# A change to a kernel

A Trainium2 kernel in raw Bass. Each change is traced through the code before it is run; then its result is given, and at the end why.

## The inputs

From the reference program:

~~~python
kernel_name = 'mk_gnn_resnorm_d2_gnn_r32_786f76'
~~~

The reference program's inputs, by name, type and shape:

~~~text
x: float32 [3125, 160]
src: int32 [103125]
dst: int32 [103125]
edge_attr_10: float32 [103125, 10]
edge_attr_4: float32 [103125, 4]
edge_attr_64: float32 [103125, 64]
node_vec1: float32 [3125, 1]
node_vec1_n2: float32 [3125, 1]
node_vec1_n3: float32 [3125, 1]
L0_gnn_lin1_ws: float32 [64, 64]
L0_gnn_lin1_wv: float32 [32, 32]
L0_gnn_fc_w1: float32 [64, 64]
L0_gnn_fc_w2: float32 [64, 224]
L0_gnn_sc_ws: float32 [64, 96]
L0_gnn_sc_wv: float32 [32, 32]
L0_gnn_lin2_ws: float32 [96, 96]
L0_gnn_lin2_wv: float32 [128, 32]
L1_gnn_Ws_sc_a: float32 [64, 64]
L1_gnn_Wv_sc_a: float32 [32, 32]
L1_gnn_Ws_sc_c: float32 [64, 64]
L1_gnn_Wv_sc_c: float32 [32, 32]
L1_gnn_Ws_l1_a: float32 [64, 64]
L1_gnn_Wv_l1_a: float32 [32, 32]
L1_gnn_Ws_l1_c: float32 [64, 64]
L1_gnn_Wv_l1_c: float32 [32, 32]
L1_gnn_W_fc1: float32 [10, 100]
L1_gnn_W_fc2: float32 [100, 192]
L1_gnn_Ws_l2_a: float32 [96, 96]
L1_gnn_Wv_l2_a: float32 [96, 96]
L1_gnn_Ws_l2_c: float32 [96, 96]
L1_gnn_Wv_l2_c: float32 [96, 96]
L1_gnn_Ws_l3: float32 [96, 64]
L1_gnn_Wv_l3: float32 [96, 32]
~~~

## The kernel

This version passes the check below. Parts that the changes do not touch are left out, as marked.

~~~python
import math
from contextlib import ExitStack
import concourse.bass as bass
from concourse import mybir
from concourse.alu_op_type import AluOpType as ALU
F32 = mybir.dt.float32
I32 = mybir.dt.int32
ACT = mybir.ActivationFunctionType
AX = mybir.AxisListType
P = 128
TILE = 128
GROUP = 2 * TILE
Q = 4
ITER = Q * GROUP
PAIR = 2 * GROUP
WIN = 32
NB = 5
S, V = 64, 32
D = S + 3 * V
EPS = 1e-5
INV_SQRT = lambda d: 1.0 / float(d) ** 0.5
class Layer:
    def __init__(self, vector_products, hidden, chunks):
        self.k = vector_products
        self.wn = 2 * S + V * self.k
        self.hidden = hidden
# ... lines 27 to 40 stand in the diff
    L0 = Layer(3, 64, [(S, P, slice(1, 4), 0), (S + P, P, slice(1, 4), 3), (S + 2 * P, 96, slice(0, 1), 6),
# ... lines 42 to 51 stand in the diff
        def sem(name):
            return ctx.enter_context(nc.semaphore(name))
        acc = sb("acc", [P, n_pad * U0])
        attr = sb("attr", [P, n_tiles, 4])
        rel = sb("rel", [P, n_pairs, 4])
        first = sb("first", [P, n_pairs], I32)
        flag = sb("flag", [P, 8], I32)
# ... lines 59 to 73 stand in the diff
        idx = sb("idx", [P, 2, 2 * Q], I32)
        prod = sb("prod", [P, Q, 2, L0.pn])
        rows = sb("rows", [P, Q, 2, D])
        hot = sb("hot", [P, 2, 4, WIN])
        whot = sb("whot", [P, 2, 4, WIN, 4])
        stage = sb("stage", [P, 2, U0 * P])
        xs = sb("xs", [S, NB, P])[:]
        xv = sb("xv", [96, NB, P])[:]
        xs_flat, xv_flat = (a.rearrange("p t n -> p (t n)") for a in (xs, xv))
# ... lines 83 to 90 stand in the diff
        tv = sb("tv", [96, NB, 2, P])[:]
        h_out = sb("h_out", [P, NB, D])[:]
        base = sb("base", [P, NB, D])[:]
        gates = sb("gates", [P, NB, 96])
        coef = sb("coef", [P, n_steps, 3, NB])
# ... lines 96 to 101 stand in the diff
        pre_ps = ps[:, 0:NB * 256].rearrange("p (t c) -> p t c", t=NB)
        turned = ps[:, 3 * 512:3 * 512 + NB * 3 * P].rearrange("p (t k c) -> p t k c", t=NB, k=3)
        LIN_BANKS = (7, 0, 1, 2, 7)
# ... lines 105 to 111 stand in the diff
        first_spread = sem("first_spread")
        setup_step = sem("setup_step")
        far_found = sem("far_found")
# ... lines 115 to 127 stand in the diff
        n1_lin, n1_lin_used, n1_stored = sem("n1_lin"), sem("n1_lin_used"), sem("n1_stored")
        n2_in, n2_staged, n2_tile, n2_scaled = sem("n2_in"), sem("n2_staged"), sem("n2_tile"), sem("n2_scaled")
        n2_summed, n2_out, n2_stored = sem("n2_summed"), sem("n2_out"), sem("n2_stored")
        var_ready = [sem("n1_var"), sem("n2_var")]
        std_ready = [sem("n1_std"), sem("n2_std")]
        chain = [sem("n1_chain"), sem("n2_chain")]
        passed = sem("passed")
        block = ctx.enter_context(nc.Block())
        def wait(eng, s, value):
            if not isinstance(value, int) or value > 0:
                eng.wait_ge(s, value)
        def hold(eng, s, value):
# ... lines 140 to 150 stand in the diff
            end = count - 1 if peel_last else count
            if end > first:
                with eng.Fori(first, end) as i:
                    body(i)
            if peel_last:
                body(count - 1)
        def spread(ap, axis, n):
            ap = ap.unsqueeze(axis)
# ... lines 159 to 201 stand in the diff
            (r1[96:128, R1S + 256:R1S + 384], comp[64:96, 0:128]),
            (r1[0:32, R1S + 384:R1S + 512], comp[64:96, 0:128]),
            (r1[0:64, R1W:R1W + 64], comp[0:64, 128:192]),
        ]
        for k in range(3):
# ... lines 207 to 213 stand in the diff
        first_f = setup[0:1, 3 * n_tiles:3 * n_tiles + n_pairs]
        o = 3 * n_tiles + n_pairs
        far_max = setup[:, o:o + 1]
        far_row = setup[0:1, o + 1:o + 2]
# ... lines 218 to 234 stand in the diff
            (r0[:, R0B:R0C].rearrange("p (k m c) -> p k m c", k=3, m=2)[:, :, 1], c0 * INV_SQRT(128)),
            (r0[:, R0C:R0D], c0 * INV_SQRT(128)), (r0[:, R0D:R0D + 96], c0 * INV_SQRT(96)),
# ... lines 237 to 243 stand in the diff
            ap = ap[bass.ds(j, 1)]
            return ap.rearrange("o p c -> (o p) c" if len(ap.shape) == 3 else "o p t c -> (o p) t c")
        def step_rows(dram):
            return dram.rearrange("(j t p) c -> j p t c", t=NB, p=P)
        def coef_of(table, j, m):
# ... lines 249 to 262 stand in the diff
            link(dve.tensor_reduce(stat[:, 0], z, AX.X, ALU.add))
            link(dve.tensor_scalar(stat[:, 1], stat[:, 0], 1.0 / D, None, ALU.mult))
            link(dve.tensor_tensor(z, z, spread(stat[:, 1], 2, D), ALU.subtract))
            link(dve.tensor_tensor(scratch, z, z, ALU.mult))
# ... lines 267 to 269 left out
        def deviation(act, l, j):
            act.wait_ge(var_ready[l], j + 1)
            act.activation(stat[:, 1], stat[:, 2], ACT.Sqrt, bias=eps[:], scale=1.0 / D).then_inc(std_ready[l], 1)
        class Link:
            def __init__(self, eng, s, start):
                self.eng, self.s, self.start, self.n = eng, s, start, 0
            def __call__(self, ins_):
                self.n += 1
                ins_.then_inc(self.s, 1)
                self.eng.wait_ge(self.s, self.start + self.n)
        class Edge:
            def __init__(self, n):
                self.loaded = sem(f"e{n}_loaded")
                self.mixed = sem(f"e{n}_mixed")
                self.hidden = sem(f"e{n}_hidden")
                self.weights = sem(f"e{n}_weights")
                self.index = [sem(f"e{n}_index{p}") for p in range(2)]
                self.rows = [sem(f"e{n}_rows{q}") for q in range(Q)]
                self.hot = sem(f"e{n}_hot")
                self.whot = sem(f"e{n}_whot")
                self.prod = sem(f"e{n}_prod")
# ... lines 291 to 295 left out
        def edge_loads(sp, l):
            e = edge[l]
            used = P if l == 0 else 10
            cols = ITER // 2 if l == 0 else ITER
            def nodes(i, par):
                sp.dma_start(idx[:, par], at(ins["src"], i)).then_inc(e.index[par], 16)
            def features(i):
                s = at(edge_feats[l], i)
                if l == 0:
                    sp.dma_start(edge_in[:, 0:512], s).then_inc(e.loaded, 16)
                else:
                    sp.dma_start(edge_in[0:10, 0:512], s[0]).then_inc(e.loaded, 16)
                    sp.dma_start(edge_in[32:42, 0:512], s[1]).then_inc(e.loaded, 16)
            def body(i, par):
                hold(sp, e.mixed, i)
                features(i)
                for q in range(Q):
                    hold(sp, e.rows[q], 32 * i)
                nodes(i + 1, par)
# ... lines 315 to 323 left out
        def edge_gathers(pool, l):
            e = edge[l]
            def body(i, par):
                hold(pool, e.index[par], 8 * i + 16 - 8 * par)
                for q in range(Q):
                    hold(pool, e.prod, i * Q + q - Q + 1)
                    for h in range(2):
                        pool.indirect_dma_start(
# ... lines 332 to 338 stand in the diff
            scale = INV_SQRT(64) if l == 0 else 1.0
            def body(i):
                act.wait_ge(e.mixed, i + 1)
                for q in range(Q):
                    wait(act, e.weights, (i - 1) * Q + q + 1)
                    act.activation(hidden[:, q * wide:(q + 1) * wide], hid_ps[:, q * wide:(q + 1) * wide], ACT.Silu,
                                   scale=scale).then_inc(e.hidden, 1)
# ... lines 346 to 349 left out
        def edge_tensor(pe, l, layer, general):
# ... lines 351 to 353 left out
            def mix(i):
                pe.wait_ge(e.loaded, loads * i + loads)
                wait(pe, e.hidden, Q * i)
                if l == 0:
                    pe.matmul(bank[0], w1_0[:], edge_in[:, 0:512], start=True, stop=True).then_inc(e.mixed, 1)
# ... lines 359 to 362 left out
            def radial(i, q):
                pe.wait_ge(e.hidden, i * Q + q + 1)
                wait(pe, e.prod, i * Q + q - 1)
                w = weights_of(q)
                for h in range(2):
                    if l == 0:
                        r = slice(64 * h, 64 * h + 64)
                        mm = pe.matmul(w[:, h, 0:layer.wn], hidden[r, q * P:(q + 1) * P], w2_0[r], start=True,
                                       stop=True)
                    else:
                        c = (2 * q + h) * P
                        mm = pe.matmul(w[:, h, 0:layer.wn], hidden[:, c:c + P], w2_1[:], start=True, stop=True)
                mm.then_inc(e.weights, 1)
            def sums(q, slot):
                o = bank[4 + slot][:, 0:WIN * layer.units].rearrange("p (n u) -> p n u", u=layer.units)
                for h in range(2):
                    t = 2 * (q % 2) + h
                    for m, (c, size, attrs, u) in enumerate(layer.chunks):
                        count = len(range(4)[attrs])
                        mm = pe.matmul(o[0:size, :, u:u + count], prod[:, q, h, c:c + size],
                                       whot[:, slot, t, :, attrs], start=(t == 0 and m == 0),
                                       stop=(t == 3 and m == len(layer.chunks) - 1), skip_group_check=True)
                mm.then_inc(e.agg, 1)
            def lagged(i, q):
# ... lines 387 to 390 left out
                if m % 2 == 0:
                    pe.wait_ge(e.whot, (i * Q + q - lag - m) // 2 + m // 2 + 1 if isinstance(i, int)
                               else i * 2 + (q - lag + 1) // 2 + 1)
                    w = (n // 2 - 1) if isinstance(i, int) else i * 2 + (q - lag) // 2 - 1
                    wait(pe, e.added, w)
                pe.wait_ge(e.prod, n + 1)
                sums(m, m // 2)
            def body(i, last=False):
                for q in range(Q):
                    radial(i, q)
                    if q == 1 and not last:
                        mix(i + 1)
                    if not general:
                        lagged(i, q)
                    elif q % 2 == 1:
                        w = i * 2 + q // 2
                        hold(pe, e.prod, i * Q + q + 1)
                        with pe.Fori(0, n_win) as v:
                            pe.wait_ge(e.whot, w * n_win + v + 1)
                            sums(q - 1, 0)
                            sums(q, 0)
# ... lines 412 to 418 left out
        def edge_vector(dve, l, layer, general):
            e = edge[l]
            U = layer.units
            def weighted_hot(w, slot, hot_slot, count, nodes):
# ... lines 423 to 425 left out
                dve.wait_ge(e.hot, count + 1)
                a = attr[:, 4 * w:4 * w + 4] if isinstance(w, int) else attr[:, bass.ds(w * 4, 4)]
                dve.tensor_tensor(whot[:, slot], spread(hot[:, hot_slot], 3, 4), spread(a, 2, WIN),
                                  ALU.mult).then_inc(e.whot, 1)
            def products(i, q):
                dve.wait_ge(e.rows[q], 32 * i + 32)
                dve.wait_ge(e.weights, i * Q + q + 1)
# ... lines 433 to 441 left out
                ins_.then_inc(e.prod, 1)
            def add(w, slot):
# ... lines 444 to 446 left out
                wait(dve, e.added, w)
                a = acc[:, bass.ds(offset, WIN * U)]
                dve.tensor_tensor(a, a, bank[4 + slot][:, 0:WIN * U], ALU.add).then_inc(e.added, 1)
            def body(i):
                for slot in range(2):
                    w = i * 2 + slot
                    if not general:
                        wait(dve, e.agg, i * Q + 2 * slot - 2)
                        weighted_hot(w, slot, slot, w, iota[:])
                        products(i, 2 * slot)
                        if not isinstance(i, int) or i > 0:
                            add(w - 2, slot)
                        products(i, 2 * slot + 1)
                        continue
                    products(i, 2 * slot)
                    products(i, 2 * slot + 1)
                    dve.tensor_copy(window[:], iota[:]).then_inc(e.window, 1)
                    hold(dve, e.window, w * (n_win + 1) + 1)
                    with dve.Fori(0, n_win) as v:
                        count = w * n_win + v
                        weighted_hot(w, 0, 0, count, window[:])
                        dve.wait_ge(e.agg, count * 2 + 2)
                        a = acc[:, bass.ds(v * (WIN * U), WIN * U)]
                        dve.tensor_tensor(a, a, bank[4][:, 0:WIN * U], ALU.add).then_inc(e.added, 1)
                        dve.wait_ge(e.added, count + 1)
                        dve.tensor_scalar(window[:], window[:], float(WIN), None, ALU.add).then_inc(e.window, 1)
                        dve.wait_ge(e.window, w * (n_win + 1) + v + 2)
            dve.memset(ps[:, 4 * 512:6 * 512], 0.0).then_inc(banks_cleared, 1)
            looped(dve, n_iter, body, first=2)
            if not general:
                for slot in range(2):
                    add(n_pairs - 2 + slot, slot)
                dve.wait_ge(e.added, n_pairs)
            dve.sem_inc(edges_done[l], 1)
# ... lines 481 to 508 stand in the diff
                sp.dma_start(xv_flat, at(ins["xv"], j)).then_inc(n1_in, 16)
            def load_rows1(j):
                sp.dma_start(x_rows, at(step_rows(ins["x_rows"]), j)).then_inc(n1_x_rows, 16)
            def store1(j):
                hold(sp, n1_lin_used, NB * j + NB)
                sp.dma_start(at(step_rows(h_dram[1]), j), h_out).then_inc(n1_stored, 16)
# ... lines 515 to 526 stand in the diff
            def load2(j):
                sp.dma_start(x_rows, at(step_rows(base_dram), j)).then_inc(n2_in, 16)
            def store2(j):
                hold(sp, n2_out, 2 * j + 2)
                sp.dma_start(at(step_rows(out), j), h_out).then_inc(n2_stored, 16)
            load2(0)
            with sp.Fori(1, n_steps) as j:
                hold(sp, n2_summed, j)
                load2(j)
                store2(j - 1)
            store2(n_steps - 1)
# ... lines 538 to 561 stand in the diff
            def turned_to_sbuf(j):
# ... lines 563 to 586 stand in the diff
            with eng.If(far_flag < 1):
                edges(eng, l, layer, False)
            with eng.Else():
                edges(eng, l, layer, True)
        @block.tensor
        def _(pe):
            pe.wait_ge(first_cast, 2)
            pe.matmul(first_bc, ones, first_f, start=True, stop=True).then_inc(first_spread, 1)
            pe.wait_ge(far_found, 1)
            pe.wait_ge(loaded, 16 * len(tables))
# ... lines 597 to 621 stand in the diff
                    pe.wait_ge(n1_staged, j * NB + t + 1)
                    pe.matmul(o[:, 0:96], xs[:, t], self0[0:S, 0:96], start=True, stop=False)
                    pe.matmul(o[:, 96:192], xv[:, t], self0[0:96, 96:192], start=False, stop=False,
                              skip_group_check=True)
                    for u in range(3):
                        pe.matmul(o[:, 96:192], unit(L0, t, u), r0[:, R0A + 96 * u:R0A + 96 * u + 96], start=False,
# ... lines 628 to 634 left out
                    pe.matmul(o[:, 0:96], unit(L0, t, 7)[0:S], r0[0:S, R0D:R0D + 96], start=False,
                              stop=True).then_inc(n1_tile, 1)
            def turn(j):
                pe.wait_ge(n1_x1, j + 1)
                for t in range(NB):
                    pe.transpose(turned[0:96, t, 1], zz_v[:, t, 0], ident[:])
                    pe.transpose(turned[0:96, t, 2], zz_v[:, t, 1], ident[:])
                    mm = pe.transpose(turned[:, t, 0], zz[:, t, 0:2 * S], ident[:])
                mm.then_inc(n1_turned, 1)
            def linears(j, scaled):
                pe.wait_ge(n1_copied, 2 * j + 2)
                for t in range(NB):
                    if t == 1:
                        pe.wait_ge(n1_scaled, scaled)
# ... lines 649 to 663 left out
                tile_sums(j, range(NB - 1, NB))
                linears(j - 1, j + 1)
            turn(n_steps - 1)
# ... lines 667 to 672 stand in the diff
                    pe.wait_ge(n2_staged, j * NB + t + 1)
                    o = bank[t][:, 0:2 * D].rearrange("p (m c) -> p m c", m=2)
                    for m, (u, k) in enumerate(((5, S), (0, P), (1, P), (4, 32))):
                        pe.matmul(o[:, :, 0:S], unit(L1, t, u)[0:k], r1[0:k, R1S + 128 * m:R1S + 128 * m + 128],
                                  start=(m == 0), stop=(m == 3))
                    pe.matmul(o[:, :, S:D], unit(L1, t, 3), r1[:, R1V:R1V + 192], start=True, stop=False)
                    for k in range(3):
                        mm = pe.matmul(o[:, :, S + V * k:S + V * k + V], unit(L1, t, k)[0:S], r1[0:S, R1W:R1W + 64],
                                       start=False, stop=(k == 2))
                    mm.then_inc(n2_tile, 1)
# ... lines 683 to 692 stand in the diff
            link(dve.tensor_copy(dst_f, dst_i))
            for m in range(2):
                dve.tensor_tensor(am[:, :, m], coef[:, :, m], coef[:, :, 2], ALU.mult)
            dve.wait_ge(first_spread, 1)
            link(dve.tensor_tensor(rel[:], dst_f.rearrange("p (w t) -> p w t", t=4), spread(first_bc, 2, 4),
# ... lines 698 to 703 left out
            link(dve.tensor_reduce(far_row, bank[6][0:1, 0:P], AX.X, ALU.max))
            link(dve.tensor_scalar(flag_f, far_row, (middle + 0.5) ** 2, None, ALU.is_gt))
            dve.tensor_copy(flag[0:1, 0:1], flag_f).then_inc(flag_ready, 1)
            dve.wait_ge(flag_spread, 1)
# ... lines 708 to 714 stand in the diff
            for tile, factor in signed:
# ... lines 716 to 735 stand in the diff
                dve.wait_ge(n1_tile, NB * j + NB)
                dve.tensor_tensor(pre, pre_ps[:, :, 0:192], spread(coef_of(coef, j, 0), 2, 192),
                                  ALU.mult).then_inc(n1_scaled, 1)
            def gated(j):
# ... lines 740 to 751 left out
                dve.tensor_tensor(zz_s, spread(z[:, :, 0:S], 2, 2), spread(ac, 3, S), ALU.mult)
                dve.tensor_tensor(zz_v, spread(z[:, :, S:D], 2, 2), spread(ac, 3, D - S), ALU.mult).then_inc(n1_x1, 1)
                assert link.n == LINKS1, link.n
            def collect(j):
                for t in range(NB):
                    dve.wait_ge(n1_lin, j * NB + t + 1)
                    o = bank[LIN_BANKS[t]]
                    dve.tensor_copy(h_out[:, t], o[:, 0:D])
                    dve.tensor_tensor(base[:, t], o[:, D:2 * D], z[:, t], ALU.add).then_inc(n1_lin_used, 1)
            scale(0)
            gated(0)
            with dve.Fori(1, n_steps) as j:
                scale(j)
                collect(j - 1)
                dve.wait_ge(n1_lin_used, NB * j)
# ... lines 767 to 773 stand in the diff
                dve.wait_ge(n2_tile, NB * j + NB)
                wait(dve, n2_out, 2 * j)
                o = ps[:, 0:NB * 512].rearrange("p (t c) -> p t c", t=NB)
                dve.tensor_tensor(z, o[:, :, 0:D], spread(coef_of(am, j, 0), 2, D), ALU.mult).then_inc(n2_scaled, 1)
                dve.tensor_tensor(scratch, o[:, :, D:2 * D], spread(coef_of(am, j, 1), 2, D),
                                  ALU.mult).then_inc(n2_scaled, 1)
# ... lines 780 to 785 left out
                wait(dve, n2_stored, 16 * j)
                dve.tensor_tensor(h_out[:, :, 0:S], z[:, :, 0:S], spread(stat[:, 0], 2, S),
                                  ALU.mult).then_inc(n2_out, 1)
                dve.tensor_tensor(h_out[:, :, S:D].rearrange("p t (c i) -> p t i c", i=3),
                                  z[:, :, S:D].rearrange("p t (i c) -> p t i c", i=3),
# ... lines 791 to 796 stand in the diff
    from concourse.bass_utils import run_bass_kernel_spmd
    x, src, dst = np.asarray(x), np.asarray(src), np.asarray(dst)
# ... lines 799 to 805 stand in the diff
        return np.pad(a, [(0, rows - a.shape[0])] + [(0, 0)] * (a.ndim - 1), **kw)
    def by_tile(a):
        return np.ascontiguousarray(np.moveaxis(a.reshape(-1, TILE, *a.shape[1:]), 0, 1))
    xp = pad(x, n_pad)
    x_rows = np.concatenate([xp[:, :S], xp[:, S:].reshape(n_pad, V, 3).transpose(0, 2, 1).reshape(n_pad, 3 * V)], 1)
    turned = x_rows.reshape(n_steps, NB * P, D).transpose(0, 2, 1)
    coef = np.concatenate([pad(a, n_pad) for a in (node_vec1, node_vec1_n2, node_vec1_n3)], 1)
    dst_p = pad(dst, e_pad, mode="edge")
    e64 = pad(edge_attr_64, e_pad).reshape(n_iter, Q, 2, TILE, 64)
    arrays = {
# ... lines 816 to 818 left out
        "src": pad(src, e_pad).reshape(n_iter, 2 * Q, TILE).transpose(0, 2, 1),
        "dst": by_tile(dst_p), "first": dst_p[::PAIR][None],
        "attr": by_tile(pad(edge_attr_4, e_pad)),
        "edge64": e64.transpose(0, 2, 4, 1, 3).reshape(n_iter, P, ITER // 2),
        "edge10": pad(edge_attr_10, e_pad).reshape(n_iter, 2, ITER // 2, 10).transpose(0, 1, 3, 2),
# ... lines 824 to 835 stand in the diff
           for k, a in arrays.items()}
    out = nc.dram_tensor("out", (n_pad, D), F32, kind="ExternalOutput").ap()
    gnn_kernel(nc, ins, out, n, e)
    r = run_bass_kernel_spmd(nc, [{f"in_{k}": a for k, a in arrays.items()}], core_ids=[0])
    return r.results[0]["out"][:n]
~~~

## The check

Each version is built for the chip and then run in the instruction-level simulator with its race detector on. The run must end, and the outputs must be finite and agree with the reference within bounds. A version can fail by a data race, a semaphore race, a deadlock, NaN or inf, wrong values, a read of memory that it has not written, or a refusal by the build. The simulator fills memory that was never written with NaN and refuses most reads of bytes that still belong to an earlier tile. The race detector takes semaphore waits and drains, with what follows from them, as order. Queue order serves between TensorE's matmuls and transposes, except in the row-tile case below; on another engine it does not order a compute instruction's write after an earlier compute instruction's read, whatever the distance. It also counts as data races, when nothing orders them, two engines on one PSUM bank and 32-partition quadrant, reads included; two matmuls from different row tiles of one tiling mode into one bank and quadrant; and two Pool instructions in which different Q7 cores both read or both write the same 16 partitions, the cores being counted from each operand's start partition. A wait on an engine's compute instruction covers its earlier compute instructions. Most reads of SBUF or PSUM bytes last written under another tensor's name are refused, padding included.

## Change 1, to the kernel above

~~~diff
--- before.py
+++ after.py
@@ -27,14 +27,41 @@
         self.pn = 2 * S + 3 * V * self.k
         self.chunks = chunks
         self.units = sum(len(range(4)[c[2]]) for c in chunks)
+R0A, R0B, R0C, R0D = 0, 3 * 96, 3 * 96 + 3 * 192, 4 * 96 + 3 * 192
+R0_COLS = R0D + 96
+R1S, R1V, R1W = 0, 4 * 128, 4 * 128 + 192
+R1_COLS = R1W + 64
+WEIGHTS = {
+    "lin0": 2 * 96,
+    "w1_0": P,
+    "w2_0": 2 * S + 3 * V,
+    "w1_1": P,
+    "w2_1": 2 * S + 2 * V,
+    "self0": 2 * 96,
+    "lin1s": 2 * S,
+    "lin1v": 4 * 96,
+    "r0": R0_COLS,
+    "l2t": 4 * 96,
+    "l3": 96,
+}
+def cross_parts():
+    parts = []
+    for k in range(3):
+        a, b = R0A + 96 * k, R0B + 192 * k + 96
+        for j, i, sign in (((k + 1) % 3, (k + 2) % 3, 1), ((k + 2) % 3, (k + 1) % 3, -1)):
+            row, col = ((64, a), (96, a), (0, b))[i]
+            parts.append((row, col + V * j, sign))
+    return parts
 def iterations(n_edges):
     return -(-n_edges // ITER) | 1
+def node_steps(n_nodes):
+    return -(-n_nodes // (NB * P)) | 1
 def gnn_kernel(nc, ins, out, n_nodes, n_edges):
     n_iter = iterations(n_edges)
     n_groups = n_iter * Q
     n_pairs = n_groups // 2
     n_tiles = 2 * n_groups
-    n_steps = -(-n_nodes // (NB * P))
+    n_steps = node_steps(n_nodes)
     n_pad = n_steps * NB * P
     n_win = -(-n_nodes // WIN)
     assert n_iter >= 4 and n_nodes + WIN - 1 <= n_pad
@@ -42,10 +69,6 @@
                        (0, S, slice(0, 1), 7)])
     L1 = Layer(2, 100, [(S, P, slice(1, 4), 0), (S + P, P, slice(0, 4, 3), 3), (0, S, slice(0, 1), 5)])
     U0, U1 = L0.units, L1.units
-    R0A, R0B, R0C, R0D = 0, 3 * 96, 3 * 96 + 3 * 192, 4 * 96 + 3 * 192
-    R0_COLS = R0D + 96
-    R1S, R1V, R1W = 0, 4 * 128, 4 * 128 + 192
-    R1_COLS = R1W + 64
     with ExitStack() as ctx:
         def sb(name, shape, dt=F32):
             return ctx.enter_context(nc.sbuf_tensor(name, shape, dt))
@@ -59,15 +82,15 @@
         iota = sb("iota", [P, WIN])
         window = sb("window", [P, WIN])
         ident = sb("ident", [P, P])
-        w1_0 = sb("w1_0", [P, P])
-        w2_0 = sb("w2_0", [P, L0.wn])
-        w1_1 = sb("w1_1", [P, P])
-        w2_1 = sb("w2_1", [P, L1.wn])
-        lin0 = sb("lin0", [P, 2 * 96])
-        self0 = sb("self0", [P, 2 * 96])
-        lin1s = sb("lin1s", [P, 2 * S])
-        lin1v = sb("lin1v", [P, 4 * 96])
-        r0 = sb("r0", [P, R0_COLS])
+        weights = sb("weights", [P, sum(WEIGHTS.values())])
+        w, o = {}, 0
+        for name, cols in WEIGHTS.items():
+            w[name] = weights[:, o:o + cols]
+            o += cols
+        lin0, w1_0, w2_0, w1_1, w2_1 = (w[name] for name in ("lin0", "w1_0", "w2_0", "w1_1", "w2_1"))
+        self0, lin1s, lin1v, r0 = (w[name] for name in ("self0", "lin1s", "lin1v", "r0"))
+        l2t, l3 = w["l2t"][0:96], w["l3"][0:96]
+        front = WEIGHTS["lin0"]
         r1 = sb("r1", [P, R1_COLS])
         edge_in = sb("edge_in", [P, ITER])
         hidden = sb("hidden", [P, ITER])
@@ -83,8 +106,9 @@
         x_rows = sb("x_rows", [P, NB, D])[:]
         pre = sb("pre", [P, NB, 192])[:]
         scratch = pre[:, :, 0:D]
-        z = sb("z", [P, NB, D])[:]
-        zz = sb("zz", [P, NB, 2 * D])[:]
+        z_all = sb("z", [P, NB * D])[:]
+        z = z_all.rearrange("p (t c) -> p t c", t=NB)
+        zz = prod[:].rearrange("p q h c -> p (q h c)")[:, 0:NB * 2 * D].rearrange("p (t c) -> p t c", t=NB)
         zz_s = zz[:, :, 0:2 * S].rearrange("p t (m c) -> p t m c", m=2)
         zz_v = zz[:, :, 2 * S:2 * D].rearrange("p t (m c) -> p t m c", m=2)
         ts = sb("ts", [P, NB, P])[:]
@@ -96,6 +120,7 @@
         am = sb("am", [P, n_steps, 2, NB])
         stat = sb("stat", [P, 3, NB])
         eps = sb("eps", [P, 1])
+        zero = sb("zero", [P, 1])
         ps = ctx.enter_context(nc.psum_tensor("ps", [P, 8 * 512], F32))
         bank = [ps[:, 512 * b:512 * b + 512] for b in range(8)]
         hid_ps = ps[:, 0:2 * 512]
@@ -105,7 +130,8 @@
         h_dram = [nc.dram_tensor(f"h{l}_rows", [n_pad, D], F32).ap() for l in range(2)]
         base_dram = nc.dram_tensor("base_rows", [n_pad, D], F32).ap()
         loaded = sem("loaded")
-        cleared = sem("cleared")
+        front_landed = sem("front_landed")
+        front_scaled = sem("front_scaled")
         weights_landed = sem("weights_landed")
         weights_scaled = sem("weights_scaled")
         first_cast = sem("first_cast")
@@ -115,13 +141,15 @@
         far_turned = sem("far_turned")
         flag_ready = sem("flag_ready")
         flag_spread = sem("flag_spread")
+        r1_cleared = sem("r1_cleared")
         comp_ready = sem("comp_ready")
         comp_scaled = sem("comp_scaled")
         comp_placed = sem("comp_placed")
         acc_zeroed = sem("acc_zeroed")
         banks_cleared = sem("banks_cleared")
         edges_done = [sem(f"edges_done{l}") for l in range(2)]
-        n0_in, n0_mm, n0_out, n0_stored = sem("n0_in"), sem("n0_mm"), sem("n0_out"), sem("n0_stored")
+        n0_in = [sem(f"n0_in{p}") for p in range(2)]
+        n0_mm, n0_out, n0_stored = sem("n0_mm"), sem("n0_out"), sem("n0_stored")
         n1_in, n1_x_rows, n1_staged, n1_tile = sem("n1_in"), sem("n1_x_rows"), sem("n1_staged"), sem("n1_tile")
         n1_scaled, n1_gates, n1_x1 = sem("n1_scaled"), sem("n1_gates"), sem("n1_x1")
         n1_turned, n1_copied = sem("n1_turned"), sem("n1_copied")
@@ -140,11 +168,12 @@
             if not isinstance(value, int) or value > 0:
                 eng.wait_ge(s, value)
                 eng.sem_inc(passed, 1)
-        def looped2(eng, body):
+        def looped2(eng, count, body):
             body(0, 0)
-            with eng.Fori(1, n_iter - 1, 2) as i:
-                body(i, 1)
-                body(i + 1, 0)
+            if count > 1:
+                with eng.Fori(1, count - 1, 2) as i:
+                    body(i, 1)
+                    body(i + 1, 0)
         def looped(eng, count, body, first=1, peel_last=False):
             for i in range(first):
                 body(i)
@@ -159,43 +188,8 @@
             shape = list(ap.shape)
             shape[axis] = n
             return ap.to_broadcast(shape)
-        fc1, fc2 = ins["L0_gnn_fc_w1"], ins["L0_gnn_fc_w2"]
-        placed = [(w1_0[0:64, 0:64], fc1), (w1_0[64:128, 64:128], fc1)]
-        for o, a, b in ((0, 0, 128), (128, 192, 224), (160, 160, 192), (192, 128, 160)):
-            placed += [(w2_0[p:p + 64, o:o + b - a], fc2[:, a:b]) for p in (0, 64)]
-        for o, a, b in ((0, 0, 128), (128, 160, 192), (160, 128, 160)):
-            placed.append((w2_1[0:100, o:o + b - a], ins["L1_gnn_W_fc2"][:, a:b]))
-        placed += [(w1_1[p:p + 10, 0:100], ins["L1_gnn_W_fc1"]) for p in (0, 32)]
-        lin2s, lin2v = ins["L0_gnn_lin2_ws"], ins["L0_gnn_lin2_wv"]
-        placed += [
-            (lin0[0:S, 0:S], ins["L0_gnn_lin1_ws"]), (self0[0:S, 0:96], ins["L0_gnn_sc_ws"]),
-            (r0[0:S, R0D:R0D + 96], lin2s[0:64]),
-        ]
-        for i in range(3):
-            placed += [
-                (lin0[V * i:V * i + V, 96 + V * i:96 + V * i + V], ins["L0_gnn_lin1_wv"]),
-                (self0[V * i:V * i + V, 96 + V * i:96 + V * i + V], ins["L0_gnn_sc_wv"]),
-            ]
-        for m, part in enumerate(("l1_a", "sc_a", "l1_c", "sc_c")):
-            r, c = S * (m // 2), S * (m % 2)
-            placed.append((lin1s[r:r + S, c:c + S], ins[f"L1_gnn_Ws_{part}"]))
-            for i in range(3):
-                placed.append((lin1v[V * i:V * i + V, m * 96 + V * i:m * 96 + V * i + V], ins[f"L1_gnn_Wv_{part}"]))
-        signs = []
-        for k in range(3):
-            a, b = R0A + 96 * k, R0B + 192 * k
-            placed.append((r0[0:64, a + V * k:a + V * k + V], lin2v[0:64]))
-            placed.append((r0[V + V * k:2 * V + V * k, b:b + 96], lin2s[64:96]))
-            placed.append((r0[V * k:V * k + V, R0C + V * k:R0C + V * k + V], lin2v[64:96]))
-            for j, i, sign in (((k + 1) % 3, (k + 2) % 3, 1), ((k + 2) % 3, (k + 1) % 3, -1)):
-                r, col = ((64, a), (96, a), (0, b + 96))[i]
-                part = r0[r:r + V, col + V * j:col + V * j + V]
-                placed.append((part, lin2v[96:128]))
-                signs.append((part, sign))
-        l2t, l3, comp = acc[0:96, 0:4 * 96], acc[0:96, 384:384 + 96], acc[0:96, 512:512 + 192]
-        for m, part in enumerate(("Ws_l2_a_t", "Ws_l2_c_t", "Wv_l2_a_t", "Wv_l2_c_t")):
-            placed.append((l2t[:, 96 * m:96 * m + 96], ins[part]))
-        placed += [(l3[:, 0:S], ins["L1_gnn_Ws_l3"]), (l3[:, S:96], ins["L1_gnn_Wv_l3"])]
+        signed = [(r0[r:r + V, c:c + V], sign * INV_SQRT(2)) for r, c, sign in cross_parts()]
+        comp = z_all[0:96, 0:192]
         comp_parts = [
             (r1[0:64, R1S:R1S + 128], comp[0:64, 0:128]),
             (r1[64:96, R1S + 128:R1S + 256], comp[64:96, 0:128]),
@@ -207,7 +201,7 @@
             for m in range(2):
                 col = R1V + 96 * m + V * k
                 comp_parts.append((r1[V + V * k:2 * V + V * k, col:col + V], comp[64:96, 128 + V * m:128 + V * m + V]))
-        setup = acc[:, 1024:]
+        setup = prod[:].rearrange("p q h c -> p (q h c)")
         dst_i = setup[:, 0:n_tiles].bitcast(I32)
         dst_f = setup[:, n_tiles:2 * n_tiles]
         far = setup[:, 2 * n_tiles:3 * n_tiles]
@@ -218,17 +212,14 @@
         flag_f = setup[0:1, o + 2:o + 3]
         flag_all = setup[:, o + 3:o + 4]
         ones = setup[0:1, o + 4:o + 4 + P]
-        SCRATCH = 1024 + o + 4 + P
-        assert n_pairs <= 512 and SCRATCH <= n_pad * U1
+        assert n_pairs <= 512 and o + 4 + P <= Q * 2 * L0.pn
         first_bc = bank[7][:, 0:n_pairs]
         tables = [(dst_i, ins["dst"]), (first[0:1, :], ins["first"]), (iota[:], ins["iota"]),
                   (ident[:], ins["ident"]), (attr[:], ins["attr"]), (coef[:], ins["coef"])]
-        clears = [w1_0[:], w1_1[:], w2_1[:], lin0[:], self0[:], lin1v[:], r0[:], r1[:]]
         c0 = INV_SQRT(64) * INV_SQRT(16)
         c1 = INV_SQRT(16)
         C_S, C_X = math.sin(math.pi / 8.0), math.cos(math.pi / 8.0)
         scaled = [
-            (lin0[0:S, 0:S], INV_SQRT(S)), (lin0[0:96, 96:192], INV_SQRT(V)),
             (self0[0:S, 0:96], INV_SQRT(S)), (self0[0:96, 96:192], INV_SQRT(V)),
             (r0[:, 0:R0B], c0 * INV_SQRT(128)),
             (r0[:, R0B:R0C].rearrange("p (k m c) -> p k m c", k=3, m=2)[:, :, 0], c0 * INV_SQRT(96) * INV_SQRT(3)),
@@ -237,7 +228,6 @@
             (lin1s[:, S:2 * S], C_S), (lin1v[0:96, 96:192], C_S),
             (lin1v[0:96, 288:384], C_S),
         ]
-        signed = [(part, sign * INV_SQRT(2)) for part, sign in signs]
         def at(ap, j):
             if isinstance(j, int):
                 return ap[j]
@@ -249,14 +239,19 @@
             if isinstance(j, int):
                 return table[:, j, m]
             return table[:, bass.ds(j, 1)].rearrange("p o m t -> p (o m) t")[:, m]
-        def stage_tiles(act, layer, staged, used, j, tiles=range(NB)):
+        x_slots = [(xs_flat, xv_flat), (ts[0:S].rearrange("p t n -> p (t n)"),
+                                        tv.rearrange("p t m n -> p (t m n)")[:, 0:NB * P])]
+        def stage_tiles(pool, layer, staged, used, j, clear):
             U = layer.units
-            for t in tiles:
+            for t in range(NB):
                 c = j * NB + t
-                wait(act, used, c if t == 0 else c - 1)
+                hold(pool, used, c if t == 0 else c - 1)
                 s = acc[:, c * (U * P):(c + 1) * (U * P)] if isinstance(c, int) else \
                     acc[:, bass.ds(c * (U * P), U * P)]
-                act.activation(stage[:, t % 2, 0:U * P], s, ACT.Copy).then_inc(staged, 1)
+                pool.tensor_copy(stage[:, t % 2, 0:U * P], s).then_inc(staged, 1)
+                if clear:
+                    hold(pool, staged, c + 1)
+                    pool.tensor_copy(s, zero[:].to_broadcast([P, U * P])).then_inc(acc_zeroed, 1)
         def unit(layer, t, u):
             return stage[:, t % 2, 0:layer.units * P].rearrange("p (n u) -> p n u", u=layer.units)[:, :, u]
         def norm(dve, l, j, link):
@@ -332,7 +327,7 @@
                             out=rows[:, q, h], out_offset=None, in_=h_dram[l],
                             in_offset=bass.IndirectOffsetOnAxis(ap=idx[:, par, 2 * q + h:2 * q + h + 1], axis=0),
                         ).then_inc(e.rows[q], 16)
-            looped2(pool, body)
+            looped2(pool, n_iter, body)
         def edge_silu(act, l):
             e = edge[l]
             wide = P if l == 0 else GROUP
@@ -481,28 +476,28 @@
         LINKS1, LINKS2 = 9, 6
         @block.sync
         def _(sp):
-            for tile, s in tables:
+            for tile, s in tables[:3]:
                 sp.dma_start(tile, s).then_inc(loaded, 16)
-            sp.wait_ge(cleared, len(clears))
-            for tile, s in placed:
-                sp.dma_start(tile, s).then_inc(weights_landed, 16)
-            def load0(j):
-                sp.dma_start(xs_flat, at(ins["xs"], j)).then_inc(n0_in, 16)
-                sp.dma_start(xv_flat, at(ins["xv"], j)).then_inc(n0_in, 16)
+            sp.dma_start(weights[:, 0:front], ins["weights"][:, 0:front]).then_inc(front_landed, 16)
+            for tile, name in zip(x_slots[0], ("xs", "xv")):
+                sp.dma_start(tile, ins[name][0]).then_inc(n0_in[0], 16)
+            for tile, s in tables[3:]:
+                sp.dma_start(tile, s).then_inc(loaded, 16)
+            sp.dma_start(weights[:, front:], ins["weights"][:, front:]).then_inc(weights_landed, 16)
+            def load0(j, par):
+                for tile, name in zip(x_slots[par], ("xs", "xv")):
+                    sp.dma_start(tile, at(ins[name], j)).then_inc(n0_in[par], 16)
             def store0(j):
                 hold(sp, n0_out, j + 1)
                 sp.dma_start(at(step_rows(h_dram[0]), j), h_out).then_inc(n0_stored, 16)
-            def rows0(j):
-                hold(sp, n0_mm, j)
-                load0(j)
-                store0(j - 1)
-            load0(0)
-            with sp.Fori(1, n_steps) as j:
-                rows0(j)
+            def rows0(j, par):
+                hold(sp, n0_mm, j + 1)
+                load0(j + 2, par)
+                store0(j)
+            load0(1, 1)
+            looped2(sp, n_steps - 2, rows0)
+            store0(n_steps - 2)
             store0(n_steps - 1)
-            sp.wait_ge(comp_scaled, 3)
-            for tile, s in comp_parts:
-                sp.dma_start(tile, s).then_inc(comp_placed, 16)
             edge_loads(sp, 0)
             def load1(j):
                 sp.dma_start(xs_flat, at(ins["xs"], j)).then_inc(n1_in, 16)
@@ -515,12 +510,17 @@
                 sp.dma_start(at(step_rows(base_dram), j), base).then_inc(n1_stored, 16)
             load1(0)
             load_rows1(0)
-            with sp.Fori(1, n_steps) as j:
-                hold(sp, n1_tile, NB * j)
-                load1(j)
-                hold(sp, n1_x1, j)
-                load_rows1(j)
+            hold(sp, n1_tile, NB)
+            load1(1)
+            hold(sp, n1_x1, 1)
+            load_rows1(1)
+            with sp.Fori(1, n_steps - 1) as j:
+                hold(sp, n1_tile, NB * j + NB)
+                load1(j + 1)
                 store1(j - 1)
+                hold(sp, n1_x1, j + 1)
+                load_rows1(j + 1)
+            store1(n_steps - 2)
             store1(n_steps - 1)
             edge_loads(sp, 1)
             sp.wait_ge(n1_stored, 32 * n_steps)
@@ -538,24 +538,24 @@
             sp.wait_ge(n2_stored, 16 * n_steps)
         @block.gpsimd
         def _(pool):
-            pool.memset(acc[:, SCRATCH:], 0.0).then_inc(acc_zeroed, 1)
+            pool.memset(zero[:], 0.0).then_inc(acc_zeroed, 1)
+            pool.memset(acc[:], 0.0).then_inc(acc_zeroed, 1)
             pool.wait_ge(n0_stored, 16 * n_steps)
             edge_gathers(pool, 0)
-            cols = n_pad * U1
-            a = 0
-            for t in range(n_steps):
-                b = min((t + 1) * NB * P * U0, cols)
-                pool.wait_ge(n1_staged, NB * (t + 1))
-                if a < b:
-                    pool.memset(acc[:, a:b], 0.0).then_inc(acc_zeroed, 1)
-                a = max(a, b)
+            pool.wait_ge(edges_done[0], 1)
+            pool.wait_ge(acc_zeroed, 2)
+            looped(pool, n_steps, lambda j: stage_tiles(pool, L0, n1_staged, n1_tile, j, True))
             pool.wait_ge(n1_stored, 32 * n_steps)
             edge_gathers(pool, 1)
-        zero_parts = len([t for t in range(n_steps) if t * NB * P * U0 < n_pad * U1])
+            pool.wait_ge(edges_done[1], 1)
+            looped(pool, n_steps, lambda j: stage_tiles(pool, L1, n2_staged, n2_tile, j, False))
         @block.scalar
         def _(act):
+            act.wait_ge(r1_cleared, 1)
+            act.wait_ge(comp_scaled, 3)
+            for tile, s in comp_parts:
+                act.dma_start(tile, s).then_inc(comp_placed, 16)
             edge_silu(act, 0)
-            act.wait_ge(edges_done[0], 1)
             def gate(j):
                 act.wait_ge(n1_scaled, j + 1)
                 act.activation(gates[:], pre[:, :, 0:96], ACT.Sigmoid).then_inc(n1_gates, 1)
@@ -563,24 +563,15 @@
                 act.wait_ge(n1_turned, j + 1)
                 act.activation(ts, turned[:, :, 0], ACT.Copy).then_inc(n1_copied, 1)
                 act.activation(tv, turned[0:96, :, 1:3], ACT.Copy).then_inc(n1_copied, 1)
-            stage_tiles(act, L0, n1_staged, n1_tile, 0)
             gate(0)
             with act.Fori(1, n_steps) as j:
-                stage_tiles(act, L0, n1_staged, n1_tile, j, range(2))
                 deviation(act, 0, j - 1)
-                stage_tiles(act, L0, n1_staged, n1_tile, j, range(2, NB))
                 turned_to_sbuf(j - 1)
                 gate(j)
             deviation(act, 0, n_steps - 1)
             turned_to_sbuf(n_steps - 1)
             edge_silu(act, 1)
-            act.wait_ge(edges_done[1], 1)
-            stage_tiles(act, L1, n2_staged, n2_tile, 0)
-            with act.Fori(1, n_steps) as j:
-                stage_tiles(act, L1, n2_staged, n2_tile, j, range(2))
-                deviation(act, 1, j - 1)
-                stage_tiles(act, L1, n2_staged, n2_tile, j, range(2, NB))
-            deviation(act, 1, n_steps - 1)
+            looped(act, n_steps, lambda j: deviation(act, 1, j))
         def branched(eng, edges, l, layer):
             eng.wait_ge(flag_ready, 1)
             far_flag = eng.value_load(flag[0:1, 0:1], min_val=0, max_val=1)
@@ -597,25 +588,26 @@
             pe.matmul(bank[6][0:1, 0:P], far_max, ident[:], start=True, stop=True).then_inc(far_turned, 1)
             pe.wait_ge(flag_ready, 1)
             pe.matmul(bank[5][:, 0:1], ones, flag_f, start=True, stop=True).then_inc(flag_spread, 1)
-            pe.wait_ge(weights_landed, 16 * len(placed))
-            for m in range(4):
-                a, b = ((0, S), (0, S), (S, 96), (S, 96))[m]
-                c = (0, 64, 128, 160)[m]
-                mm = pe.matmul(bank[4][0:96, c:c + b - a], l2t[:, 96 * m:96 * m + 96], l3[:, a:b], start=True,
+            pe.wait_ge(front_scaled, 2)
+            def rows0(j, par):
+                pe.wait_ge(n0_in[par], 16 * j + 32 - 16 * par)
+                wait(pe, n0_out, j)
+                s, v = (a.rearrange("p (t n) -> p t n", t=NB) for a in x_slots[par])
+                for t in range(NB):
+                    pe.matmul(pre_ps[:, t, 0:S], s[:, t], lin0[0:S, 0:S], start=True, stop=True)
+                    mm = pe.matmul(pre_ps[:, t, S:D], v[:, t], lin0[0:96, 96:192], start=True, stop=True)
+                mm.then_inc(n0_mm, 1)
+            looped2(pe, n_steps, rows0)
+            pe.wait_ge(weights_landed, 16)
+            for m, (a, b, c) in enumerate(((0, S, 0), (0, S, 64), (S, 96, 128), (S, 96, 160))):
+                mm = pe.matmul(bank[7][0:96, c:c + b - a], l2t[:, 96 * m:96 * m + 96], l3[:, a:b], start=True,
                                stop=True)
             mm.then_inc(comp_ready, 1)
-            pe.wait_ge(weights_scaled, len(scaled) + len(signed))
-            def rows0(j):
-                pe.wait_ge(n0_in, 32 * j + 32)
-                wait(pe, n0_out, j)
-                for t in range(NB):
-                    pe.matmul(pre_ps[:, t, 0:S], xs[:, t], lin0[0:S, 0:S], start=True, stop=True)
-                    mm = pe.matmul(pre_ps[:, t, S:D], xv[:, t], lin0[0:96, 96:192], start=True, stop=True)
-                mm.then_inc(n0_mm, 1)
-            looped(pe, n_steps, rows0)
             pe.wait_ge(n0_out, n_steps)
+            pe.wait_ge(comp_scaled, 3)
             branched(pe, edge_tensor, 0, L0)
             pe.wait_ge(edges_done[0], 1)
+            pe.wait_ge(weights_scaled, len(scaled) + len(signed))
             def tile_sums(j, tiles):
                 for t in tiles:
                     o = pre_ps[:, t]
@@ -667,6 +659,7 @@
             linears(n_steps - 1, n_steps)
             branched(pe, edge_tensor, 1, L1)
             pe.wait_ge(edges_done[1], 1)
+            pe.wait_ge(comp_placed, 16 * len(comp_parts))
             def rows2(j):
                 wait(pe, n2_scaled, 2 * j)
                 for t in range(NB):
@@ -683,10 +676,13 @@
             looped(pe, n_steps, rows2)
         @block.vector
         def _(dve):
-            for tile in clears:
-                dve.memset(tile, 0.0).then_inc(cleared, 1)
+            dve.memset(r1[:], 0.0).then_inc(r1_cleared, 1)
             dve.memset(eps[:], EPS).then_inc(setup_step, 1)
             dve.memset(ones, 1.0).then_inc(first_cast, 1)
+            dve.wait_ge(front_landed, 16)
+            dve.tensor_scalar(lin0[0:S, 0:S], lin0[0:S, 0:S], INV_SQRT(S), None, ALU.mult).then_inc(front_scaled, 1)
+            dve.tensor_scalar(lin0[0:96, 96:192], lin0[0:96, 96:192], INV_SQRT(V), None,
+                              ALU.mult).then_inc(front_scaled, 1)
             dve.wait_ge(loaded, 16 * len(tables))
             link = Link(dve, setup_step, 1)
             dve.tensor_copy(first_f, first[0:1, :]).then_inc(first_cast, 1)
@@ -708,7 +704,13 @@
             link(dve.tensor_copy(flag_all, bank[5][:, 0:1]))
             link(dve.scalar_tensor_tensor(out=rel[:], in0=spread(first_bc, 2, 4), scalar=flag_all,
                                           in1=rel[:], op0=ALU.mult, op1=ALU.add))
-            dve.wait_ge(weights_landed, 16 * len(placed))
+            def rows0(j):
+                dve.wait_ge(n0_mm, j + 1)
+                wait(dve, n0_stored, 16 * j)
+                dve.tensor_tensor(h_out, pre_ps[:, :, 0:D], spread(coef_of(coef, j, 0), 2, D),
+                                  ALU.mult).then_inc(n0_out, 1)
+            looped(dve, n_steps, rows0)
+            dve.wait_ge(weights_landed, 16)
             for tile, factor in scaled:
                 dve.tensor_scalar(tile, tile, factor, None, ALU.mult).then_inc(weights_scaled, 1)
             dve.wait_ge(weights_scaled, len(scaled))
@@ -716,20 +718,11 @@
                 dve.tensor_scalar(tile, tile, factor, None, ALU.mult).then_inc(weights_scaled, 1)
             dve.wait_ge(comp_ready, 1)
             g = c1 * C_X
-            dve.tensor_scalar(comp[0:64, :], bank[4][0:64, 0:192], g, None, ALU.mult).then_inc(comp_scaled, 1)
-            dve.tensor_scalar(comp[64:96, 0:128], bank[4][64:96, 0:128], g * INV_SQRT(3), None,
+            dve.tensor_scalar(comp[0:64, :], bank[7][0:64, 0:192], g, None, ALU.mult).then_inc(comp_scaled, 1)
+            dve.tensor_scalar(comp[64:96, 0:128], bank[7][64:96, 0:128], g * INV_SQRT(3), None,
                               ALU.mult).then_inc(comp_scaled, 1)
-            dve.tensor_scalar(comp[64:96, 128:192], bank[4][64:96, 128:192], g, None,
+            dve.tensor_scalar(comp[64:96, 128:192], bank[7][64:96, 128:192], g, None,
                               ALU.mult).then_inc(comp_scaled, 1)
-            def rows0(j):
-                dve.wait_ge(n0_mm, j + 1)
-                wait(dve, n0_stored, 16 * j)
-                dve.tensor_tensor(h_out, pre_ps[:, :, 0:D], spread(coef_of(coef, j, 0), 2, D),
-                                  ALU.mult).then_inc(n0_out, 1)
-            looped(dve, n_steps, rows0)
-            dve.wait_ge(n0_stored, 16 * n_steps)
-            dve.wait_ge(comp_placed, 16 * len(comp_parts))
-            dve.memset(acc[:, 0:SCRATCH], 0.0).then_inc(acc_zeroed, 1)
             dve.wait_ge(acc_zeroed, 2)
             branched(dve, edge_vector, 0, L0)
             def scale(j):
@@ -767,7 +760,7 @@
                 gated(j)
                 dve.wait_ge(n1_stored, 32 * j)
             collect(n_steps - 1)
-            dve.wait_ge(acc_zeroed, 2 + zero_parts)
+            dve.wait_ge(acc_zeroed, 2 + NB * n_steps)
             branched(dve, edge_vector, 1, L1)
             def rows2(j):
                 link = Link(dve, chain[1], j * LINKS2)
@@ -791,6 +784,42 @@
                                   spread(spread(stat[:, 0], 2, 3), 3, V), ALU.mult).then_inc(n2_out, 1)
                 assert link.n == LINKS2, link.n
             looped(dve, n_steps, rows2)
+def placed_weights(given):
+    import numpy as np
+    tiles = {name: np.zeros((P, cols), np.float32) for name, cols in WEIGHTS.items()}
+    def put(name, row, col, block):
+        tiles[name][row:row + block.shape[0], col:col + block.shape[1]] = block
+    g0 = {name[len("L0_gnn_"):]: np.asarray(a) for name, a in given.items() if name.startswith("L0_gnn_")}
+    g1 = {name[len("L1_gnn_"):]: np.asarray(a) for name, a in given.items() if name.startswith("L1_gnn_")}
+    for h in range(2):
+        put("w1_0", S * h, S * h, g0["fc_w1"])
+        put("w1_1", 32 * h, 0, g1["W_fc1"])
+        for col, a, b in ((0, 0, 128), (128, 192, 224), (160, 160, 192), (192, 128, 160)):
+            put("w2_0", S * h, col, g0["fc_w2"][:, a:b])
+    for col, a, b in ((0, 0, 128), (128, 160, 192), (160, 128, 160)):
+        put("w2_1", 0, col, g1["W_fc2"][:, a:b])
+    put("lin0", 0, 0, g0["lin1_ws"])
+    put("self0", 0, 0, g0["sc_ws"])
+    for i in range(3):
+        put("lin0", V * i, 96 + V * i, g0["lin1_wv"])
+        put("self0", V * i, 96 + V * i, g0["sc_wv"])
+    for m, part in enumerate(("l1_a", "sc_a", "l1_c", "sc_c")):
+        put("lin1s", S * (m // 2), S * (m % 2), g1[f"Ws_{part}"])
+        for i in range(3):
+            put("lin1v", V * i, 96 * m + V * i, g1[f"Wv_{part}"])
+    lin2s, lin2v = g0["lin2_ws"], g0["lin2_wv"]
+    put("r0", 0, R0D, lin2s[0:64])
+    for k in range(3):
+        put("r0", 0, R0A + 96 * k + V * k, lin2v[0:64])
+        put("r0", V + V * k, R0B + 192 * k, lin2s[64:96])
+        put("r0", V * k, R0C + V * k, lin2v[64:96])
+    for row, col, _ in cross_parts():
+        put("r0", row, col, lin2v[96:128])
+    for m, part in enumerate(("Ws_l2_a", "Ws_l2_c", "Wv_l2_a", "Wv_l2_c")):
+        put("l2t", 0, 96 * m, g1[part].T)
+    put("l3", 0, 0, g1["Ws_l3"])
+    put("l3", 0, S, g1["Wv_l3"])
+    return np.concatenate(list(tiles.values()), 1)
 def kernel(x, src, dst, edge_attr_10, edge_attr_4, edge_attr_64, node_vec1, node_vec1_n2, node_vec1_n3, **weights):
     import numpy as np
     import concourse.bacc as bacc
@@ -799,7 +828,7 @@
     n, e = x.shape[0], src.shape[0]
     n_iter = iterations(e)
     e_pad = n_iter * ITER
-    n_steps = -(-n // (NB * P))
+    n_steps = node_steps(n)
     n_pad = n_steps * NB * P
     def pad(a, rows, **kw):
         a = np.asarray(a)
@@ -824,12 +853,7 @@
         "iota": np.tile(np.arange(WIN, dtype=np.float32), (P, 1)),
         "ident": np.eye(P, dtype=np.float32),
     }
-    for name, w in weights.items():
-        w = np.asarray(w)
-        if name[-6:] in ("s_l2_a", "s_l2_c", "v_l2_a", "v_l2_c"):
-            arrays[name[-7:] + "_t"] = w.T
-        else:
-            arrays[name] = w
+    arrays["weights"] = placed_weights(weights)
     nc = bacc.Bacc("TRN2", target_bir_lowering=False, num_devices=1)
     arrays = {k: np.ascontiguousarray(a) for k, a in arrays.items()}
     ins = {k: nc.dram_tensor(f"in_{k}", a.shape, mybir.dt.from_np(a.dtype), kind="ExternalInput").ap()
~~~

### Trace

**Step 1. The hunks.**
- Module level: `WEIGHTS`, `cross_parts`, and `node_steps`, which makes the step count odd.
- SBUF: one `weights` tensor holds the views `lin0` to `l3`. `z_all` underlies `z`. `zz` becomes a view of `prod`. `zero` is new.
- Semaphores: `front_landed`, `front_scaled`, `r1_cleared`, and `n0_in` split by parity.
- `looped2` takes a count.
- The `placed` list goes to the host. `comp` moves from `acc` to `z_all[0:96, 0:192]`, and `setup` moves from `acc` to `prod`.
- `x_slots` uses `xs`/`xv` and `ts`/`tv`. `stage_tiles` moves to Pool and clears `acc` as it goes.
- SP: new load order, two-slot `rows0`, a reordered node-1 loop, and no `comp_parts` DMAs.
- Pool: memsets `zero` and `acc`, then stages. ACT: issues the `comp_parts` DMAs.
- PE: `rows0` first, then the composite matmuls in bank 7. The `comp_placed` wait now stands before `rows2`.
- DVE: scales `lin0` early, runs `rows0` earlier, and loses its waits on `n0_stored` and `comp_placed`.
- Host: `placed_weights` packs the array.

**Step 2. Weight views and packing.** The column counts are 192, 128, 224, 128, 192, 192, 128, 384, 1056, 384 and 96. `w2_0` = 2·64+3·32 = 224 matches `L0.wn`, and `w2_1` = 192 matches `L1.wn`. The host concatenates in dict order, as the SBUF offsets do. In `cross_parts`, b already contains the +96 that the old code added, so the blocks agree. Blocks not put are zeros from `np.zeros`, which replaces the memsets. Packing is sound.

**Step 3. Front weights.** SP increments `front_landed` by 16 and DVE waits for 16. DVE scales the two disjoint parts of `lin0`, and PE waits for `front_scaled` at 2. The other DMA covers `weights[:, front:]`, disjoint bytes. PE waits for `weights_landed` before `l2t`, and for all `weights_scaled` before node 1. Closed.

**Step 4. Two-slot node 0.** For j=0, PE waits on `n0_in[0]` for 32; j=2 waits for 64. On parity 1, j=1 gives 16+32−16 = 32 and j=3 gives 64. SP loads step 0 and step 1, then holds `n0_mm` at j+1 before loading j+2 into the same slot. With n_steps = 5, `looped2(sp, 3, rows0)` runs j = 0, 1, 2, loading 2, 3, 4. The final stores are 3 and 4. No slot is overwritten early and none is missed. The slot in `tv` is 96 by 640 columns out of 1280, so it fits.

**Step 5. Is bank 7 free for the composite?** `first_bc` occupies bank 7 and DVE last reads it in the linked `scalar_tensor_tensor` before its `rows0`. PE reaches the bank 7 matmuls after `wait(act...)`-style waits on `n0_out` in `rows0(j)`, j ≥ 1. Correction: that wait is PE's own `wait(pe, n0_out, j)`. It follows the DVE read, given more than one step. Then `comp_scaled` at 3 orders DVE's bank 7 reads before edge work. No collision.

**Step 6. `setup` and `zz` in `prod`.** `prod` has 4·2·416 = 3328 columns and `zz` uses 1600. PE's reads of `far_max`, `ones` and `flag_f` are covered by `far_turned` and `flag_spread` before DVE overwrites them. PE's reads in `sums` increment `e.agg`, which leads to `add` and the final `e.added` wait before DVE leaves the branch. PE's transposes of `zz` precede `n1_lin`, which `collect` waits for before layer 1 products. Closed.

**Step 7. Pool staging.** The slot is t % 2, and with five tiles t=4 and the next t=0 both use slot 0. `hold(pool, used, c if t == 0 else c - 1)` demands c for t=0, so PE has finished. The clear waits `hold(pool, staged, c + 1)`, so the read of `s` is complete. `zero` is read only after `acc_zeroed` reaches 2. The total of 2 + 5·n_steps matches DVE's wait. Both operands span all partitions in SBUF, so Pool may touch them and each Q7 core keeps to its own 16.

**Step 8. Node-1 SP order and deadlock.** In trip j, SP holds `n1_tile` at 5j+5, loads xs/xv, stores j−1 after `n1_lin_used` reaches 5j, then holds `n1_x1` at j+1. DVE's `gated(j)` is preceded by `collect(j-1)`, which feeds that store without needing `n1_x1` at j+1. DVE's `wait_ge(n1_stored, 32*j)` is met by a store issued before that hold. No cycle appears. `x_rows` for j was loaded in the previous trip.

**Step 9. Who holds `comp` until its DMAs have read it?** DVE writes `comp` in `z_all[0:96, 0:192]`, incrementing `comp_scaled` to 3. ACT waits for that and for `r1_cleared`, then issues `act.dma_start(tile, s).then_inc(comp_placed, 16)`. Each DMA reads bytes of `z`. The landing in `r1` is guarded by PE's wait before `rows2`.

The other side is the reuse of `z`. Its flat columns 0 to 191 are `z[:, 0, 0:160]` and `z[:, 1, 0:32]`. In node 1 `norm` runs `link(dve.tensor_tensor(z, z, spread(stat[:, 1], 2, D), ALU.subtract))`, a write over all of `z` on every partition, in `gated(0)`'s work.

What orders the DMA reads before that write? The removed line `dve.wait_ge(comp_placed, 16 * len(comp_parts))` used to do so. Now the only printed `comp_placed` wait is PE's, after `edges_done[1]`, which DVE itself raises only after node 1 is finished.

**Step 10. Could another semaphore carry that order?** ACT's later increments, `e.hidden` and `n1_gates`, show that ACT issued the DMAs, not that they completed. The Trainium skill's DMA page says the author's ordering is the completion semaphore at its full count. SP's completions belong to other DMAs, and Pool's gathers to others again. No path reaches DVE. The full body of `gated` is left out, but it is unchanged and the old wait stood elsewhere. In time the DMAs would long be over, so values would likely stay right; the detector uses order, not elapsed time.

**Step 11. Weighing.** Loads, staging, `prod` reuse and loop counts close. The unordered pair is ACT's composite DMAs reading `z` against DVE's first node-1 write of `z`. It exists on every schedule and precedes any value effect. The forecast is a data race over `z`.

Verdict before the run: it fails with a data race (chance of passing: 10 in 100).

### Result

The version failed with a data race.

~~~text
RaceCondition: Single-core race (core 0)
WRITE(z) without proper synchronization with prior op READ(z) that updates comp_placed to 64, but this WRITE only waited on comp_placed >= 0. The prior op is SDMA packets on HWDGE queue of Activation (qActDynamicHW) engines 0,1,2,3,4,5,6,7,8,9,10,11,12,13,14,15 (#3 on engine 0).
Prior Instruction I-802 : ACT DMACopy out=[dt.float32@r1_set+384:[[768, 32], [1, 128]]] in=[dt.float32@z_set+51200:[[800, 32], [1, 128]]] queue=qActDynamicHW mode=Copy oob_is_err=True cce_op=AluOpType.bypass single_packet=False ant_dge_precooked=False  update:S[comp_placed]+=16
Current Instruction I-3186 : DVE TensorTensor wait:S[n1_gates]>=1 out=[dt.float32@z_set:[[800, 128], [160, 5], [1, 64]]] in=[dt.float32@pre_set:[[960, 128], [192, 5], [1, 64]], dt.float32@gates_set:[[480, 128], [96, 5], [1, 64]]] op=AluOpType.mult  update:S[n1_chain]++1
~~~

## Trying a fix

Steps 9 and 10 found it: `READ(z)` is ACT's fourth composite DMA, `comp[64:96, 0:128]` (51200 = 64 · 800), which takes `comp_placed` to 64. DVE's multiply into `z` awaited `n1_gates` only. DVE needs the full `16 * len(comp_parts)` before `scale(0)`.

~~~diff
--- before.py
+++ after.py
@@ -726,4 +726,5 @@
             dve.wait_ge(acc_zeroed, 2)
             branched(dve, edge_vector, 0, L0)
+            dve.wait_ge(comp_placed, 16 * len(comp_parts))
             def scale(j):
                 dve.wait_ge(n1_tile, NB * j + NB)
~~~

The full count covers every composite DMA before DVE's first node-1 write of `z`. No cycle arises: ACT issues them before `edge_silu`, needing only `r1_cleared` and `comp_scaled`, both raised earlier by DVE. The other dropped wait, on `n0_stored`, still reaches DVE through Pool's wait and the `e.rows` gathers. The remaining risk is a later fault hidden behind this one, in staging or the `prod` views, whose printed orders close. Chance of passing: 86 in 100.

The patched version passed the check.

The passing run confirms that the missing `comp_placed` wait was the fault; the patched version was not run on a chip. It cures the fault and keeps the change whole. `scale(0)`, which writes only `pre`, now waits too, an overlap given up. "`n1_gates` only" holds for the multiply's own wait, not for DVE: `scale(0)` had already waited for `n1_tile`. The wait could also stand between `scale(0)` and `gated(0)`: it would still precede DVE's first node-1 write of `z`, and it would leave `scale(0)` free of it.

## Why change 1 failed

The deciding rule comes from the Trainium skill's DMA page: the completion semaphore at its full count shows that a DMA's data has moved. An increment by the issuing engine does not. Before the change `comp` lay in `acc`, and DVE's wait stood ahead of its memset of those bytes.

Nothing orders this pair on a chip either, and a late read could put node-1 values of `z`, such as `pre` times `gates`, into `r1`. The whole first edge layer runs in between, so harm is unlikely; not run.

The trace in hindsight. Steps 9 and 10 decided it, and their deciding points hold. Recounted: 3328 columns of `prod`, 1600 of `zz`, 192 − 160 = 32 columns in the second tile, waits 32 and 64, 5j for the store, 2 + 5·n_steps; all hold. Step 4's five steps are not printed as such but follow from the 3125 rows of `x`: `-(-3125 // (NB * P)) | 1` = 5.

Step 9 placed `norm` in `gated(0)`, which rests on left-out lines; the message names the multiply by `gates` instead. Step 10's "values would likely stay right" is a guess, not run. The patched version adds one wait and passes, so the checker found no fault in the places closed in steps 2 to 8.

To carry over. When a scratch buffer that DMAs read moves onto another tensor's bytes, list the later writes to the new host's bytes, and check that each is ordered after a wait for those DMAs' completion semaphore at its full count, whether on the writer's own engine or through a chain of other waits. A wait deleted along with the old host's clearing may be the one needed.
